# A change to a kernel

A Trainium2 kernel in Tile. Each change is traced through the code before it is run; then its result is given, and at the end why.

## The inputs

The reference program's inputs, by name, type and shape:

~~~text
x: float32 [4, 32, 128, 128]
L0_conv_key_w: float32 [1, 16, 16, 9, 2]
L0_conv_key_skip_w: float32 [1, 16]
L0_conv_key_skip_b: float32 [16]
L0_conv_query_w: float32 [1, 16, 16, 9, 2]
L0_conv_query_skip_w: float32 [1, 16]
L0_conv_query_skip_b: float32 [16]
L0_conv_value_w: float32 [1, 16, 16, 9, 2]
L0_conv_value_skip_w: float32 [1, 16]
L0_conv_value_skip_b: float32 [16]
L0_conv_proj_w: float32 [16, 1, 32, 17, 2]
L0_conv_proj_skip_w: float32 [16, 1]
L0_conv_proj_skip_b: float32 [1]
L0_conv_norm1_g: float32 [1]
L0_conv_norm1_b: float32 [1]
L0_conv_attn_norm_g: float32 [1]
L0_conv_attn_norm_b: float32 [1]
L0_conv_norm2_g: float32 [1]
L0_conv_norm2_b: float32 [1]
L0_conv_mixer_w1: float32 [1, 1, 32, 17, 2]
L0_conv_mixer_skip_w1: float32 [1, 1]
L0_conv_mixer_skip_b1: float32 [1]
L0_conv_mixer_norm_g1: float32 [1]
L0_conv_mixer_norm_b1: float32 [1]
L0_conv_mixer_w2: float32 [1, 1, 32, 17, 2]
L0_conv_mixer_skip_w2: float32 [1, 1]
L0_conv_mixer_skip_b2: float32 [1]
L0_conv_mixer_norm_g2: float32 [1]
L0_conv_mixer_norm_b2: float32 [1]
L0_conv_mixer_out_g: float32 [1]
L0_conv_mixer_out_b: float32 [1]
L0_ffn_W: float32 [128, 128]
L0_ffn_V: float32 [128, 128]
L0_ffn_gamma: float32 [128]
L0_ffn_beta: float32 [128]
L1_conv_bias: float32 [1, 32, 1, 1]
L1_conv_up_filter: float32 [1, 1, 12, 12]
L1_conv_dn_filter: float32 [1, 1, 12, 12]
L1_ffn_W: float32 [128, 128]
L1_ffn_V: float32 [128, 128]
L1_ffn_gamma: float32 [128]
L1_ffn_beta: float32 [128]
~~~

## The kernel

This version passes the check below. Parts that the changes do not touch are left out, as marked.

~~~python
from contextlib import ExitStack
import numpy as np
import concourse.bass as bass
import concourse.tile as tile
from concourse import mybir
from concourse._compat import with_exitstack
from concourse.masks import make_identity
F32 = mybir.dt.float32
AF = mybir.ActivationFunctionType
ALU = mybir.AluOpType
AX = mybir.AxisListType
PSUM = bass.MemoryType.PSUM
P = 128
NB, NT = 4, 32
# ... lines 15 to 26 left out
TM, TP = 4, 8
# ... lines 28 to 31 left out
SCALARS = [
    "proj_skip_b", "norm1_g", "norm1_b", "attn_norm_g", "attn_norm_b", "norm2_g", "norm2_b",
# ... lines 34 to 41 left out
C_SW = C_CR + 128
C_EH2 = C_SW + 256
C_DCB = C_EH2 + 128
# ... lines 45 to 53 left out
C_N = C_DB + NB
# ... lines 55 to 58 left out
def _constants():
# ... lines 60 to 83 left out
    c[0:32, C_EH2 : C_EH2 + 128] = sh.real
    c[32:64, C_EH2 : C_EH2 + 128] = -sh.imag
    c[64:128, C_EH2 : C_EH2 + 128] = c[0:64, C_EH2 : C_EH2 + 128]
# ... lines 87 to 117 left out
):
    nc = tc.nc
    mm = nc.tensor.matmul
    tt = nc.vector.tensor_tensor
    stt = nc.vector.scalar_tensor_tensor
    ts = nc.vector.tensor_scalar
    keep = ctx.enter_context(tc.tile_pool(name="keep", bufs=1))
    l0 = ctx.enter_context(ExitStack())
    first = l0.enter_context(tc.tile_pool(name="first", bufs=1))
    small = l0.enter_context(tc.tile_pool(name="small0", bufs=3))
    XA = keep.tile([P, NB, NT, P], F32, name="XA")
    WXY = keep.tile([P, 4 * P * TP * NB + 2048], F32, name="WXY")
    WX = WXY[:, : 4 * P * TP * NB].rearrange("p (o h n) -> p o h n", o=4, h=P)
    cst = first.tile([P, C_N], F32, name="cst")
    nc.scalar.dma_start(cst, consts)
    sc = keep.tile([P, N_SC], F32, name="sc")
    nc.scalar.dma_start(sc, scal.partition_broadcast(P))
    fw = keep.tile([P, 2, 258], F32, name="fw")
    nc.scalar.dma_start(fw, ffn)
    ident = keep.tile([P, P], F32, name="ident")
    make_identity(nc, ident)
    mean_mat = keep.tile([P, P], F32, name="mean_mat")
    nc.vector.memset(mean_mat, 1.0 / P)
    ones_col = keep.tile([P, 1], F32, name="ones_col")
    nc.vector.memset(ones_col, 1.0)
    neg_half = keep.tile([P, NG], F32, name="neg_half")
# ... lines 144 to 147 left out
    def scalar(name):
        o = len(HEAD_VECTORS) * NH + SCALARS.index(name)
        return sc[:, o : o + 1]
# ... lines 151 to 153 left out
    def per_head(v):
        return v.unsqueeze(2).broadcast_to([P, NH, NT])
    def per_token(v):
        return v.unsqueeze(1).broadcast_to([P, NH, NT])
    def halves(n, k):
        e = [n * i // k for i in range(k + 1)]
        return [slice(a, b) for a, b in zip(e, e[1:])]
    dcm = cst[:, C_DCM : C_DCM + 1]
# ... lines 162 to 175 left out
    def row_stats_of(st, j, t, batches=range(NB)):
        for b in batches:
            nc.vector.bn_stats(st[:, j * NB + b, :], XA[:, b, t, :])
    def affine(st, n, eps, tag):
        m, v = (sm([P, NG], k)[:, : n * NB] for k in ("ln_m", "ln_v"))
        r, o = (sm([P, NG], f"{tag}_{k}")[:, : n * NB] for k in "ro")
        row_stats(st[:, : n * NB], n * NB, m, v)
        rsqrt(r, v, eps, n * NB)
        stt(o, m, -1.0, r, ALU.mult, ALU.mult)
        return r, o
    def of_token(v, j):
        return lambda b: v[:, j * NB + b : j * NB + b + 1]
    class Inputs:
        def __init__(self, layer, own, *pools):
# ... lines 190 to 196 stand in the diff
            nc.vector.tensor_copy(self.t, p)
            self.stats = own.tile([P, NT, 6], F32, name=f"bn{layer}")
        def use(self, wk, ps_t, ps_w):
            self.wk, self.ps_t, self.ps_w = wk, ps_t, ps_w
        def normalised(self, t, r, n, vector=True):
            xn = self.wk.tile([P, NB, P], F32, tag="xn", name="xn")
            for b in range(NB):
                if vector and b % 2 == 0:
                    ts(xn[:, b, :], XA[:, b, t, :], r(b), n(b), ALU.mult, ALU.add)
                else:
                    nc.scalar.activation(xn[:, b, :], XA[:, b, t, :], AF.Identity, bias=n(b), scale=r(b))
            return xn
        def transposed(self, xn):
# ... lines 210 to 224 stand in the diff
        for out_, w, part, first_ in ((0, dr, 0, True), (0, ndi, 1, False), (1, di, 0, True), (1, dr, 1, False)):
            for b in range(NB):
                mm(p[32 * b : 32 * b + 32, out_, :], w, a1(part, b), start=first_, stop=not first_)
        return p
    def inverse_columns(g, ps, sb):
        Q = []
        p1 = [ps.tile([P, 4, P], F32, tag=f"inv1{k}", name="ps_inv1") for k in range(2)]
        for i in range(4):
            for k in range(2):
                for b in (0, 2, 1, 3):
                    q = slice(32 * b, 32 * b + 32)
                    mm(p1[b // 2][64 * (b % 2) : 64 * (b % 2) + 64, i, :], g(q, i, 1 - k),
                       cst[q, C_SW + 128 * k : C_SW + 128 * k + 128], start=(k == 0), stop=(k == 1))
        for k in range(2):
            t = sb.tile([P, 4, P], F32, tag=f"invq{k}", name="invq")
# ... lines 240 to 255 stand in the diff
    m2v = mw.tile([P, 2, KH], F32, name="m2v")
    YH = WXY[:, 12288:].rearrange("p (a k t) -> p a k t", k=KH, t=NT)
    Y3, H1 = YH[:, 0:3], YH[:, 3:6]
    f1B, r1B = (mw.tile([P, P], F32, name=k) for k in ("f1B", "r1B"))
    q1L = mw.tile([P, NT], F32, name="q1L")
    sg, nsg = (mw.tile([P, 1], F32, name=k) for k in ("sg", "nsg"))
    ones_sq = mw.tile([P, P], F32, name="ones_sq")
    nc.vector.memset(ones_sq, 1.0)
    att = l0.enter_context(ExitStack())
    aw = att.enter_context(tc.tile_pool(name="attw", bufs=1))
    KQ, WQ = 16, 9
    MQ = KQ * WQ
    HB = 16
# ... lines 269 to 285 left out
    psa = early.enter_context(tc.tile_pool(name="psa", bufs=2, space=PSUM))
    psb = early.enter_context(tc.tile_pool(name="psb", bufs=3, space=PSUM))
    ps1 = early.enter_context(tc.tile_pool(name="ps1", bufs=1, space=PSUM))
    def big(name):
        return psb.tile([P, 512], F32, tag="big", name=name)
    psc = ps1.tile([P, NH, NT], F32, name="psc")
    for b in range(NB):
        for t0 in range(0, NT, TC):
            nc.sync.dma_start(XA[:, b, t0 : t0 + TC, :], x[b, t0 : t0 + TC].rearrange("t h w -> h t w"))
    nc.gpsimd.memset(CTbd, 0.0)
    nc.gpsimd.tensor_copy(rep4, cst[:, C_ID : C_ID + 32].unsqueeze(1).broadcast_to([P, 4, 32]))
    wp = early.enter_context(tc.tile_pool(name="wprep", bufs=1))
    H = 32
    def weights():
        def sec(W, o, r, n):
            return W[:, o + r * n * NH : o + (r + 1) * n * NH].rearrange("p (k h) -> p k h", h=NH)
        def over(v, n):
            return v[:H].unsqueeze(1).broadcast_to([H, n, NH])
        def real_weights(W, a, b, n):
            ar, ai, br, bi = sec(W, a, 0, n), sec(W, a, 1, n), sec(W, b, 0, n), sec(W, b, 1, n)
            tt(ar, ar, br, ALU.add)
            stt(ai, bi, cst[:H, C_SIG : C_SIG + 1], ai, ALU.mult, ALU.add)
# ... lines 308 to 319 left out
        def transposed(W, n, name):
            p = big("ps_wt").rearrange("p (a w) -> p a w", w=H)
            for r in range(2):
                for j in range(n):
                    nc.tensor.transpose(p[:, n * r + j, :], W[:, r, 8 * j : 8 * j + 8].rearrange("p k h -> p (k h)"),
                                        ident[0:H, 0:H])
# ... lines 326 to 329 left out
        def pick(k):
            sel = wp.tile([P, NH, 32], F32, tag="sel", name="sel")
            nc.gpsimd.tensor_copy(sel, ident[:, 16 * k : 16 * k + 16].unsqueeze(2).broadcast_to([P, NH, 32]))
# ... lines 333 to 347 left out
        cl = cst[:H, C_CL : C_CL + 16].unsqueeze(2).broadcast_to([H, 16, NH])
# ... lines 349 to 365 left out
        for k in range(8):
            p = big("ps_mrep")[:, : 16 * WQ].rearrange("p (g a w) -> p g a w", g=4, w=WQ)
            for g, lhs in enumerate(pick(k)):
                mm(p[:, g], lhs, MT, start=True, stop=True)
            nc.scalar.copy(Mrep.rearrange("p g r (j k w) -> p g (r j) k w", k=8, w=WQ)[:, :, :, k, :], p)
# ... lines 371 to 377 left out
        tp = cst[:, C_TP : C_TP + 1]
# ... lines 379 to 382 left out
        ts(m2v[:, 0, 0:1], m2v[:, 0, 0:1], cst[:, C_HP : C_HP + 1], None, ALU.mult)
        ts(m2v[:, 1], m12[:, 1, 0], tp, None, ALU.mult)
        yield True
        for q in halves(2 * KH, 3):
            n = q.stop - q.start
            m1x = wp.tile([H, 22, KW], F32, tag="temp0", name="m1x")[:, :n]
            tt(m1x, m12[0:H, 0].rearrange("p r k -> p (r k)")[:, q].unsqueeze(2).broadcast_to([H, n, KW]),
               ident[0:H, 0:KW].unsqueeze(1).broadcast_to([H, n, KW]), ALU.mult)
            p = big("ps_m1")[:, : n * KW].rearrange("p (k w) -> p k w", w=KW)
            mm(p, ones_sq[0:H, :], m1x, start=True, stop=True)
            nc.scalar.copy(m1T.rearrange("p r k w -> p (r k) w")[:, q], p)
# ... lines 394 to 418 left out
        for k in range(8):
            lhs = pick(k)
            for g in (0, 2):
                p = big("ps_drep")[:, : 16 * KW].rearrange("p (g a w) -> p g a w", g=2, w=KW)
                for i in range(2):
                    mm(p[:, i], lhs[g + i], DT, start=True, stop=True)
                nc.scalar.copy(Drep[:, g : g + 2].rearrange("p g r (j k) w -> p g (r j) k w", k=8)[:, :, :, k, :], p)
            yield True
    with (
        tc.tile_pool(name="a1", bufs=2) as a1p,
        tc.tile_pool(name="sco", bufs=1) as sp,
    ):
        rv4 = WXY[:, 17536:18048].rearrange("p (b q t) -> p b q t", b=NB, q=4)
        factors = {}
        def stats(k):
            b, t0 = k // 2, HB * (k % 2)
            st = a1p.tile([P, HB, 6], F32, name="st")
            for i in range(HB):
                nc.vector.bn_stats(st[:, i, :], XA[:, b, t0 + i, :])
# ... lines 438 to 442 left out
            tt(rv4[:, b, :, t0 : t0 + HB], var.unsqueeze(1).broadcast_to([P, 4, HB]),
               r.unsqueeze(1).broadcast_to([P, 4, HB]), ALU.mult)
            factors[k] = r, nmr
        def normalise(k):
            b, t0 = k // 2, HB * (k % 2)
            r, nmr = factors.pop(k)
            for i in range(HB):
                u = XA[:, b, t0 + i, :]
# ... lines 451 to 454 left out
        def transform(k):
            b, t0 = k // 2, HB * (k % 2)
            if t0 == 0:
                pfs[b] = ps1.tile([P, NT, 16], F32, tag="pf", name="ps_pf")
            A1 = a1p.tile([P, HB, 130], F32, name="A1")
            for n, j in enumerate(range(0, HB, 3)):
                m = min(3, HB - j)
                p = psa.tile([P, 3, 130], F32, tag="st1", name="ps_st1")
                for i in range(m):
                    mm(p[:, i, :], XA[:, b, t0 + j + i, :], cst[:, C_E : C_E + 130], start=True, stop=True)
                if n % 2 == 0:
                    nc.vector.tensor_copy(A1[:, j : j + m, :], p[:, :m])
                else:
                    nc.scalar.copy(A1[:, j : j + m, :], p[:, :m])
                yield True
            dr, di, ndi = (cst[:, C_DW + 32 * i : C_DW + 32 * i + 32] for i in range(3))
            for part in range(2):
                for g in range(4):
                    half, r = divmod(g, 2)
                    w = (di if r else dr) if part == 0 else (dr if r else ndi)
                    mm(pfs[b][32 * g : 32 * g + 32, t0 : t0 + HB, :], w,
                       A1[:, :, 32 * part + 16 * half : 32 * part + 16 * half + 16], start=(part == 0), stop=(part == 1))
            p = big("ps_pr").rearrange("p (j k) -> p j k", k=32)
            for part in range(2):
                for half in range(2):
                    q = slice(64 * half, 64 * half + 64)
                    a = (A1[:, :, 64 + 32 * half : 96 + 32 * half] if part == 0 else
                         A1[:, :, 128:130].unsqueeze(2).broadcast_to([P, HB, 16, 2]))
                    mm(p[q], cst[:, C_CR + 64 * part : C_CR + 64 * part + 64], a, start=(part == 0), stop=(part == 1))
            dst = Rn[:, :, b * NT + t0 : b * NT + t0 + HB].rearrange("p h j -> p j h")
            if k % 2 == 0:
                nc.vector.tensor_copy(dst, p)
            else:
                nc.scalar.copy(dst, p)
            yield True
        def scores(b):
            FF = sp.tile([P, 2, 16, NT], F32, tag="KM", name="FF")
            Fe, F4 = FF[:, 0], FF[:, 1]
            nc.scalar.copy(Fe.rearrange("p k t -> p t k"), pfs.pop(b))
            nc.vector.transpose(F4.rearrange("p k w -> p (k w)"), Fe.rearrange("p k t -> p (k t)"))
            yield True
            for g in range(4):
                half, r = divmod(g, 2)
                q = slice(32 * g, 32 * g + 32)
                p = big("ps_fr")[:, : 16 * KW].rearrange("p (k w) -> p k w", w=KW)
                mm(p, rep4[q].rearrange("p h s -> p (h s)"), F4[q, :, :KW], start=True, stop=True)
                o = KH * r + 16 * half
                nc.scalar.copy(Frep[:, b, o : o + 16, :], p)
# ... lines 503 to 509 left out
            every = FK.unsqueeze(1).broadcast_to([P, 4, 2, MQ])
            tt(KM, Mrep[:, :, 0].unsqueeze(2).broadcast_to([P, 4, 2, MQ]), every, ALU.mult)
            yield True
            p = big("ps_fq")
            for k in range(3):
                nc.tensor.transpose(p[:96, 32 * k : 32 * k + 32], fk[0:32, 96 * k : 96 * k + 96], ident[0:32, 0:32])
            FQ = sp.tile([96, 3, 32], F32, tag="FQ", name="FQ")
            nc.scalar.copy(FQ, p[:96, :96].rearrange("p (k t) -> p k t", k=3))
# ... lines 518 to 524 left out
            for k in range(3):
                p = big("ps_kt").rearrange("p (g n) -> p g n", g=4)
                for g in range(4):
                    nc.tensor.transpose(p[:96, g], KM[:, g].rearrange("p r m -> p (r m)")[:, 96 * k : 96 * k + 96], ident)
                nc.scalar.copy(KT[:, k], p[:96])
# ... lines 530 to 536 left out
        next(prepare)
        stats(0)
        stats(1)
        before = None
        for k in range(2 * NB):
            normalise(k)
            if k + 2 < 2 * NB:
                stats(k + 2)
            for _ in transform(k):
                next(prepare, None)
                if before is not None:
                    next(before, None)
            if k % 2 == 1:
# ... lines 550 to 552 left out
                next(before)
        p = big("ps_s4")[:, :NB]
# ... lines 555 to 559 left out
        next(before, None)
        pg = big("pg")[:, :P]
        for h in range(32):
            mm(pg, Rn[:, h, :], Rn[:, h, :], start=(h == 0), stop=(h == 31))
            if h % 8 == 7:
                next(before, None)
        d4 = sp.tile([P, NB], F32, name="d4")
        tt(d4, s4, cst[:, C_DB : C_DB + NB], ALU.mult)
        nc.vector.tensor_reduce(sT, d4, AX.X, ALU.add)
        sd = sp.tile([P, NT], F32, name="sd")
        ts(sd, cst[:, C_ID : C_ID + 32], sT, None, ALU.mult)
        for b in range(NB):
            q = slice(32 * b, 32 * b + 32)
            nc.vector.tensor_copy(gram[q, :], pg[q, 32 * b : 32 * b + 32])
        p = big("ps_sl")[:, :NT]
        mm(p, cst[:, C_BO : C_BO + 128], sd, start=True, stop=True)
# ... lines 576 to 595 left out
        p = big("ps_pt").rearrange("p (g n) -> p g n", g=4)
        for g in range(4):
            nc.tensor.transpose(p[:, g], Pm[:, 4 * g : 4 * g + 4, :].rearrange("p h s -> p (h s)"), ident)
        tt(PTs[:, 0].rearrange("p g (b t) -> p g b t", b=NB), p.rearrange("p g (b t) -> p g b t", b=NB),
           s4.unsqueeze(1).unsqueeze(3).broadcast_to([P, 4, NB, NT]), ALU.mult)
# ... lines 601 to 609 left out
        tt(C, C, cst[:, C_ID : C_ID + 32], ALU.add)
        nc.vector.transpose(CT, C)
        for b in range(NB):
            q = slice(32 * b, 32 * b + 32)
# ... lines 614 to 619 left out
    psm = mixing.enter_context(tc.tile_pool(name="psm", bufs=2, space=PSUM))
    def mix():
        for k, w0 in enumerate(range(0, P, 4)):
            pt = psm.tile([P, 4, P], F32, name="pt")
            for i in range(4):
                nc.tensor.transpose(pt[:, i, :], XA[:, :, :, w0 + i].rearrange("p b t -> p (b t)"), ident)
            uT = mp.tile([P, 4, P], F32, name="uT")
            nc.scalar.copy(uT, pt)
# ... lines 628 to 630 left out
            dst = XA[:, :, :, w0 : w0 + 4].rearrange("p b t w -> p w (b t)")
            if k % 4 == 3:
                nc.vector.tensor_copy(dst, pm)
            else:
                nc.scalar.copy(dst, pm)
# ... lines 636 to 644 left out
    with tc.tile_pool(name="ps2f", bufs=2, space=PSUM) as ps2f:
        for q in halves(2 * KH, 3):
            n = q.stop - q.start
            p = ps2f.tile([P, 22, KW], F32, tag="cf", name="ps_cf")
            for b in range(NB):
                c = slice(32 * b, 32 * b + 32)
                mm(p[c, :n], CTbd[c, c], Frep[c, b, q], start=True, stop=True)
            nc.scalar.copy(FmT[:, q], p[:, :n])
# ... lines 653 to 655 left out
    with (
        tc.tile_pool(name="df", bufs=3) as dfp,
        tc.tile_pool(name="psy", bufs=1, space=PSUM) as psy,
    ):
        ys = [psy.tile([P, 16, KW], F32, name=f"ps_y{k}") for k in range(4)]
        for g in range(4):
            for b0 in (0, 2):
                next(mixed)
                next(mixed)
                df = []
                for b in (b0, b0 + 1):
                    t = dfp.tile([P, 2, 2, KH * KW], F32, name="df")
                    tt(t, Drep[:, g].rearrange("p x k w -> p x (k w)").unsqueeze(2).broadcast_to([P, 2, 2, KH * KW]),
                       Frep[:, b].rearrange("p (r k) w -> p r (k w)", r=2).unsqueeze(1).broadcast_to([P, 2, 2, KH * KW]),
                       ALU.mult)
                    df.append(t.rearrange("p x r (k w) -> p x r k w", w=KW))
                for k in range(4):
                    r, half = divmod(k, 2)
                    q = slice(16 * half, 16 * half + 16)
                    for x_ in range(2):
                        for b in (b0, b0 + 1):
                            c = slice(32 * b, 32 * b + 32)
                            mm(ys[k][c], PTs[:, 1 if (x_ == 1 and r == 0) else 0, g, c],
                               df[b - b0][:, x_, r ^ x_, q], start=(g == 0 and x_ == 0), stop=(g == 3 and x_ == 1))
                    if k % 2 == 1:
                        next(mixed)
        for k in range(4):
# ... lines 683 to 686 left out
            else:
                nc.scalar.copy(dst, ys[k])
# ... lines 689 to 691 left out
    with (
        tc.tile_pool(name="nrm", bufs=1) as np_,
        tc.tile_pool(name="ps3", bufs=1, space=PSUM) as ps3,
    ):
# ... lines 696 to 700 left out
        def weighted(o, t):
            c = np_.tile([P, KW], F32, tag="wc", name="wc")
            nc.vector.tensor_reduce(c, t.rearrange("p r k w -> p w (r k)"), AX.X, ALU.add)
            tt(c, c, cst[:, C_TW : C_TW + KW], ALU.mult)
# ... lines 705 to 715 left out
        var, v0, r1, s, a, f1, e1, k1, q1 = (one(k) for k in ("var", "v0", "r1", "s", "a", "f1", "e1", "k1", "q1"))
# ... lines 717 to 731 left out
        tt(s, r1, scalar("attn_norm_g"), ALU.mult)
# ... lines 733 to 737 left out
        tt(f1, a, scalar("mixer_skip_w1"), ALU.mult)
# ... lines 739 to 749 left out
        stt(HT[:, :, :, :KW], Ym, f1, GT, ALU.mult, ALU.add)
# ... lines 751 to 755 left out
        for v, dst in ((f1, f1B), (r1, r1B)):
            d = np_.tile([P, P], F32, tag="dg", name="dg")
            ts(d, ident, v, None, ALU.mult)
            p = ps3.tile([P, P], F32, tag="dg", name="ps_dg")
            mm(p, ones_sq, d, start=True, stop=True)
            nc.scalar.copy(dst, p)
        d = np_.tile([P, NT], F32, name="dq")
        ts(d, cst[:, C_ID : C_ID + 32], q1, None, ALU.mult)
        p = ps3.tile([P, NT], F32, tag="dq", name="ps_dq")
        mm(p, cst[:, C_BO : C_BO + 128], d, start=True, stop=True)
        nc.scalar.copy(q1L, p)
        nc.scalar.activation(sg, k1, AF.Gelu)
        ts(nsg, sg, -1.0, None, ALU.mult)
    att.close()
    inputs = None
# ... lines 771 to 784 stand in the diff
        ts(w2d, w2, 2.0, None, ALU.mult)
        tt(w2s, w2, w2, ALU.mult)
        chunks = NT // TM
        Z, SQ, Fz, G, gB, xin = {}, {}, {}, {}, {}, {}
        def pair(b0):
            return b0, b0 + 1
        def load(c, b0):
            t = m2.tile([P, 2, TM, P], F32, tag="xin", name="xin")
            for b in pair(b0):
                nc.sync.dma_start(t[:, b - b0], x[b, c * TM : (c + 1) * TM].rearrange("t h w -> h t w"))
            xin[c, b0] = t
        def first_mixer(c, b0, Q):
            if b0 == 0:
                Z[c] = m2.tile([P, NB, TM, P], F32, tag="Z", name="Z")
                SQ[c] = m2.tile([P, NB, TM, 2], F32, tag="SQ", name="SQ")
                nc.gpsimd.memset(SQ[c][:, 0:2, :, 1], 0.0)
            p2 = inverse_rows(Q, b0, ps4)
            for b in pair(b0):
                z = Z[c][:, b]
                for i in range(TM):
                    j = b * NT + c * TM + i
                    stt(z[:, i], XA[:, b, c * TM + i, :], f1B[:, j : j + 1], p2[b - b0][:, i], ALU.mult, ALU.add)
                nc.scalar.activation(z, z, AF.Gelu)
        def squares(c, b0):
            if b0 == 0:
                for b in pair(b0):
                    for i in range(TM):
                        junk = m2.tile([P, P], F32, tag="junk", name="junk")
                        nc.scalar.activation(junk, Z[c][:, b, i], AF.Square, bias=nsg, accum_out=SQ[c][:, b, i, 0:1])
                return
            st = m1.tile([P, 2 * TM, 2, 3], F32, tag="zst", name="zst")
            for b in pair(b0):
                for i in range(TM):
                    nc.vector.bn_stats(st[:, (b - b0) * TM + i].rearrange("p h s -> p (h s)"), Z[c][:, b, i])
            d = m1.tile([P, 2 * TM, 2], F32, tag="zd", name="zd")
            ts(d, st[:, :, :, 1], nsg, None, ALU.add)
            stt(d, d, P / 2.0, d, ALU.mult, ALU.mult)
            tt(SQ[c][:, b0 : b0 + 2].rearrange("p b t h -> p (b t) h"), d, st[:, :, :, 2], ALU.add)
        def transform(c):
            A = m1.tile([P, NB * TM, 64], F32, tag="A", name="A")
            for b0 in (0, 2):
                p = ps4.tile([P, 512], F32, tag="big", name="ps_st1").rearrange("p (t k) -> p t k", k=64)
                for b in pair(b0):
                    for t in range(TM):
                        mm(p[:, (b - b0) * TM + t, :], Z[c][:, b, t, :], cst[:, C_E : C_E + 64], start=True, stop=True)
                nc.scalar.copy(A[:, b0 * TM : (b0 + 2) * TM, :], p)
            pf = forward_cols(lambda r, b: A[:, b * TM : (b + 1) * TM, 32 * r : 32 * r + 32], TM * KH, ps4)
            Fz[c] = m2.tile([P, 2, TM, KH], F32, tag="Fz", name="Fz")
            nc.scalar.copy(Fz[c], pf.rearrange("p r (t k) -> p r t k", k=KH))
        def second_mixer(c):
            tr = slice(c * TM, (c + 1) * TM)
            sq = m1.tile([P, 2, TM, KH], F32, tag="sq", name="sq")
# ... lines 837 to 839 left out
            pq = m1.tile([P, 2, TM, KH], F32, tag="pq", name="pq")
            tt(pq, sq[:, 0].unsqueeze(1).broadcast_to([P, 2, TM, KH]),
               m2v.unsqueeze(2).broadcast_to([P, 2, TM, KH]), ALU.mult)
            parts = m1.tile([P, 3, TM], F32, tag="parts", name="parts")
            nc.vector.tensor_reduce(parts[:, 0:2], pq, AX.X, ALU.add)
            ts(parts[:, 2], Fz[c][:, 0, :, 16], dcm, None, ALU.mult)
            ps = ps4.tile([P, 512], F32, tag="big", name="ps_st")[:, : 5 * TM]
            mm(ps[:, : 3 * TM], cst[:, C_BO : C_BO + 128], parts.rearrange("p k t -> p (k t)"), start=True, stop=True)
            for b in range(NB):
                mm(ps[32 * b : 32 * b + 32, 3 * TM :], ones_sq[:, 0:32], SQ[c][:, b].rearrange("p t h -> p (t h)"),
                   start=True, stop=True)
            sa = m1.tile([P, 5 * TM], F32, tag="sa", name="sa")
            nc.vector.tensor_copy(sa, ps)
# ... lines 853 to 855 left out
            s2, s3, vm, d, al, ga, de = (
                m1.tile([P, TM], F32, tag=k, name=k) for k in ("s2", "s3", "vm", "d", "al", "ga", "de"))
            rsqrt(s2, v2, 1e-5, TM)
            pool = nc.gpsimd.tensor_tensor
            G[c] = m2.tile([P, TM, 3, KH], F32, tag="G3", name="G3")
            g1 = m1.tile([P, TM, KH], F32, tag="g1", name="g1")
            g2 = m1.tile([P, TM, KH], F32, tag="g2", name="g2")
            wr, wi = (m12[:, 1, r].unsqueeze(1).broadcast_to([P, TM, KH]) for r in range(2))
# ... lines 864 to 886 left out
            ex = m1.tile([P, NB, TM], F32, tag="ex", name="ex")
            tt(ex, cst[:, C_DCB : C_DCB + 128].rearrange("p (b t) -> p b t", b=NB)[:, :, :TM],
               ga.unsqueeze(1).broadcast_to([P, NB, TM]), ALU.mult)
            ps = ps4.tile([P, 512], F32, tag="big", name="ps_gb")[:, : NB * TM]
            mm(ps, ones_sq, ex.rearrange("p b t -> p (b t)"), start=True, stop=True)
            gB[c] = m2.tile([P, NB * TM], F32, tag="gB", name="gB")
            nc.scalar.copy(gB[c], ps)
            tt(al, s3, s2, ALU.mult)
            tt(al, al, q1L[:, tr], ALU.mult)
            tt(de, ga, mz, ALU.mult)
            ts(de, de, -1.0, bsum, ALU.mult, ALU.add)
            tt(de, de, q1L[:, tr], ALU.mult)
            tt(G[c], G[c], al.unsqueeze(2).unsqueeze(3).broadcast_to([P, TM, 3, KH]), ALU.mult)
# ... lines 900 to 909 stand in the diff
                    a = XA[:, b, t0 + i, :]
                    stt(a, p2[b - b0][:, i], r1B[:, j : j + 1], xi[:, b - b0, i], ALU.mult, ALU.add)
                    k = b * TM + i
                    stt(a, Z[c][:, b, i], gB[c][:, k : k + 1], a, ALU.mult, ALU.add)
        beside, stats, norm, xn, xt = {}, {}, {}, {}, {}
        def at(slot, f, *args):
            beside.setdefault(slot, []).append((f, args))
        def chunk_stats(c, b0):
            if b0 == 0:
                stats[c] = sm([P, TM * NB, 6], "f_st")
            for j in range(TM):
                row_stats_of(stats[c], j, c * TM + j, pair(b0))
        def chunk_norm(c):
# ... lines 923 to 934 stand in the diff
                at(g, chunk_stats, c, 0)
# ... lines 936 to 942 stand in the diff
        def of_H1(q, t, k):
            return H1[q, k, :, t].rearrange("p r k -> p (r k)")
        QI, steps = first_halves(of_H1, 0), None
        for c in range(chunks + 1):
            S = c - 1
            for slot in range(4):
                b0 = 2 * (slot % 2)
                if slot < 2 and c < chunks:
                    first_mixer(c, b0, QI)
# ... lines 952 to 961 stand in the diff
                if slot == 2:
                    if S >= 0:
                        residual(S, 0, QS_)
                    if c < chunks:
                        load(c, 0)
                        squares(c, 2)
                        transform(c)
# ... lines 969 to 980 stand in the diff
                for f, args in beside.pop(4 * c + slot, ()):
                    f(*args)
        for slot in sorted(beside):
            for f, args in beside[slot]:
                f(*args)
    l0.close()
    def sequential():
        nonlocal small
        small = ctx.enter_context(tc.tile_pool(name="small1", bufs=3))
        xtp = ctx.enter_context(tc.tile_pool(name="xtp", bufs=1))
        wk = ctx.enter_context(tc.tile_pool(name="wk", bufs=2))
        ups = ctx.enter_context(tc.tile_pool(name="ups", bufs=1))
        ps_s = ctx.enter_context(tc.tile_pool(name="ps_s", bufs=2, space=PSUM))
        ps_t = ctx.enter_context(tc.tile_pool(name="ps_t", bufs=2, space=PSUM))
        ps_u = ctx.enter_context(tc.tile_pool(name="ps_u", bufs=2, space=PSUM))
        ps_d = ctx.enter_context(tc.tile_pool(name="ps_d", bufs=1, space=PSUM))
        ps_w = ctx.enter_context(tc.tile_pool(name="ps_w", bufs=1, space=PSUM))
# ... lines 998 to 1002 left out
        class Ffn:
            def __init__(self, layer):
                self.w = fw[:, layer, 0:128]
                self.gamma, self.beta = fw[:, layer, 256:257], fw[:, layer, 257:258]
                p = ps_w.tile([P, 2, P], F32, tag="w", name="ps_wt")
                nc.tensor.transpose(p[:, 0, :], self.w, ident)
                nc.tensor.transpose(p[:, 1, :], fw[:, layer, 128:256], ident)
                self.t = xtp.tile([P, 2, P], F32, name=f"wvt{layer}")
                nc.vector.tensor_copy(self.t, p)
                self.stats = xtp.tile([P, NT, 6], F32, name=f"bn{layer}")
            def add_stats(self, t):
                p = ps_w.tile([P, NB, P], F32, tag="w", name="ps_wx")
                mm(p, self.t[:, 0, :], XT[:, :, t, :], start=True, stop=True)
                nc.vector.bn_stats(self.stats[:, t, :], p.rearrange("p b w -> p (b w)"))
            def batch_norm(self, layer):
                mv = xtp.tile([P, 2], F32, name=f"mv{layer}")
                nc.vector.bn_aggr(mv, self.stats.rearrange("p t s -> p (t s)"))
# ... lines 1020 to 1025 left out
                ts(diag, ident, s[:, 0:1], None, ALU.mult)
                p = ps_w.tile([P, P], F32, tag="w", name="ps_ws")
# ... lines 1028 to 1030 left out
                p2 = ps_w.tile([1, P], F32, tag="w", name="ps_bias")
                mm(p2, s[:, 1:2], ident, start=True, stop=True)
                self.bias = xtp.tile([1, P], F32, name=f"bias{layer}")
                nc.vector.tensor_copy(self.bias, p2)
# ... lines 1035 to 1045 left out
        def layer_norm_affine(t, eps):
            st = sm([P, NB, 6], "ln_st")
            for b in range(NB):
                nc.vector.bn_stats(st[:, b, :], XA[:, b, t, :])
# ... lines 1050 to 1054 left out
        def normalised(dst, t, r, n):
            for b in range(NB):
                ts(dst(b), XA[:, b, t, :], r[:, b : b + 1], n[:, b : b + 1], ALU.mult, ALU.add)
        def to_features(t, ffn_):
            r, n = layer_norm_affine(t, 1e-5)
            xn = wk.tile([P, NB, P], F32, tag="tmp", name="xn")
            normalised(lambda b: xn[:, b, :], t, r, n)
            p = ps_t.tile([P, NB, P], F32, tag="t", name="ps_xt")
            for b in range(NB):
                nc.tensor.transpose(p[:, b, :], xn[:, b, :], ident)
            nc.vector.tensor_copy(XT[:, :, t, :], p)
            ffn_.add_stats(t)
        def rows_of(y):
            p = ps_t.tile([P, NB, P], F32, tag="t", name="ps_y")
            for b in range(NB):
                nc.tensor.transpose(p[:, b, :], y[:, b, :], ident)
            return p
        f0, f1 = Ffn(0), Ffn(1)
# ... lines 1073 to 1077 left out
        with tc.tile_pool(name="stage", bufs=1) as stage:
# ... lines 1079 to 1094 left out
        def convolve(t):
            r, n = layer_norm_affine(t, 1e-6)
            ts(n, n, token_bias(t), None, ALU.add)
            normalised(lambda b: xp[:, b, PAD : PAD + P], t, r, n)
            for ph in range(4):
# ... lines 1100 to 1102 left out
                for i, e in enumerate(taps):
# ... lines 1104 to 1114 left out
            tt(XA[:, :, t, :], XA[:, :, t, :], p, ALU.add)
        prev = zero[:, :]
        for t in range(NT):
            y, prev = f0.chunk(t, prev)
            tt(XA[:, :, t, :], XA[:, :, t, :], rows_of(y), ALU.add)
            convolve(t)
            to_features(t, f1)
        f1.batch_norm(1)
        prev = zero[:, :]
        for t in range(NT):
            y, prev = f1.chunk(t, prev)
            res = wk.tile([P, NB, P], F32, tag="tmp", name="res")
            tt(res, XA[:, :, t, :], rows_of(y), ALU.add)
            nc.sync.dma_start(out[:, t].rearrange("b w c -> w b c"), res)
    def parallel():
        nonlocal small
        small = ctx.enter_context(tc.tile_pool(name="small1", bufs=3))
        xtp = ctx.enter_context(tc.tile_pool(name="xtp", bufs=1))
        wk = ctx.enter_context(tc.tile_pool(name="wk", bufs=2))
        ups = ctx.enter_context(tc.tile_pool(name="ups", bufs=1))
        ps_t = ctx.enter_context(tc.tile_pool(name="ps_t", bufs=2, space=PSUM))
        ps_w = ctx.enter_context(tc.tile_pool(name="ps_w", bufs=1, space=PSUM))
        turned = ctx.enter_context(tc.tile_pool(name="turned", bufs=1, space=bass.MemoryType.DRAM)).tile(
            [NT * NB, P, P], F32, name="turned")
        rest = WXY[:, 4 * P * TP * NB :]
# ... lines 1140 to 1142 left out
        class Recurrence(Inputs):
            @classmethod
            def over(cls, inputs):
                f = cls.__new__(cls)
                f.__dict__.update(inputs.__dict__)
                return f
            def scan(self, after=None):
                mv = xtp.tile([P, 2], F32, name=f"mv{self.layer}")
                nc.vector.bn_aggr(mv, self.stats.rearrange("p t s -> p (t s)"))
# ... lines 1152 to 1156 left out
                G = rest[:, 1024 : 1024 + QS * P].rearrange("p (q n) -> p q n", q=QS)
# ... lines 1158 to 1160 left out
                with tc.tile_pool(name="ps_s", bufs=1, space=PSUM) as ps_s:
                    def step(q, dst, prev, h):
# ... lines 1163 to 1165 left out
                        stt(p4, WX[:, :, h, :], s[:, 0:1], p4, ALU.mult, ALU.add)
                        nc.scalar.activation(dst, p4, AF.Sigmoid, bias=s[:, 1:2])
                        return dst
                    def tokens(v):
                        return v.rearrange("p (o n) -> p o n", o=4)
                    prev = [tokens(guess)] * QS
                    for k in range(WARM):
                        for q in range(QS):
# ... lines 1174 to 1177 left out
                            prev[q] = step(q, tokens(dst), prev[q], (q * LEN - WARM + k) % P)
                    nc.vector.tensor_copy(G[:, 0, NB:], last[:, : (NT - 1) * NB])
                    prev[0] = tokens(G[:, 0])
                    for i in range(LEN):
                        for q in range(QS):
                            h = q * LEN + i
                            if after is None:
                                y = WX[:, :, h, :]
                            else:
                                y = wk.tile([P, NT * NB], F32, tag=f"y{q}", name=f"y{q}")
                                ys[q, i] = y
                                y = tokens(y)
                            prev[q] = step(q, y, prev[q], h)
                        if after is not None and i > 0:
                            after(i - 1, [ys.pop((q, i - 1)) for q in range(QS)])
                    if after is not None:
                        after(LEN - 1, [ys.pop((q, LEN - 1)) for q in range(QS)])
                d = wk.tile([P, QS, NT * NB], F32, tag="d", name="d")
                tt(tokens(d[:, 0]), tokens(last), prev[QS - 1], ALU.subtract)
                for q in range(1, QS):
                    tt(tokens(d[:, q]), tokens(G[:, q]), prev[q - 1], ALU.subtract)
# ... lines 1199 to 1201 left out
            def rows(self, t):
                p = ps_t.tile([P, NB, P], F32, tag="t", name="ps_y")
                for b in range(NB):
                    nc.tensor.transpose(p[:, b, :], WX[:, t // TP, :, t % TP * NB + b], ident)
                return p
        f0 = Recurrence.over(inputs)
        f0.use(wk, ps_t, ps_w)
        f1 = Recurrence(1, xtp, wk, ps_t, ps_w)
# ... lines 1210 to 1213 left out
        nc.gpsimd.tensor_copy(shifts[:, PAD : PAD + P], ident)
        def by_taps(f, n):
            return f.rearrange("p b q -> p q b")[:, :n, :]
        with (
            tc.tile_pool(name="stage", bufs=1) as stage,
            tc.tile_pool(name="tiny", bufs=1) as tiny,
        ):
            for k, rows, cols in ((2, UR, UC), (3, DR, DC)):
# ... lines 1222 to 1224 left out
                    e0 = stage.tile([P, 12, P], F32, name="e0")
                    if up_:
                        e1 = stage.tile([P, 12, P], F32, name="e1")
                        nc.sync.dma_start(e0, up[0, r])
                        nc.sync.dma_start(e1, up[1, r])
                        if r == 0:
                            nc.gpsimd.tensor_copy(F[:, 0, :], e0[:, :, P // 2])
                            nc.gpsimd.tensor_copy(F[:, 1, :], e1[:, :, P // 2])
                        nc.gpsimd.tensor_tensor(e0, e0, e1, ALU.add)
                    else:
                        nc.sync.dma_start(e0, dn[r])
                        nc.gpsimd.tensor_copy(F[:, r, :], e0[:, :, P // 2])
                    nc.vector.tensor_reduce(rows[:, r, :], e0.rearrange("p b q -> p q b"), AX.X, ALU.add)
                fsq = tiny.tile([P, 3, 12], F32, tag="fsq", name="fsq")
# ... lines 1239 to 1245 stand in the diff
                total = tiny.tile([P, 2], F32, tag="total", name="total")
                nc.vector.tensor_reduce(total, sums, AX.X, ALU.add)
                rsum = tiny.tile([P, 2], F32, tag="rsum", name="rsum")
                nc.vector.tensor_reduce(rsum, F, AX.X, ALU.add)
                bound = tiny.tile([P, 1], F32, tag="bound", name="bound")
                tt(bound, total[:, 0:1], total[:, 0:1], ALU.mult)
                stt(bound, bound, FILTER_TOL * FILTER_TOL, total[:, 1:2], ALU.mult, ALU.mult)
                d = tiny.tile([P, 2, 12], F32, tag="fd", name="fd")
                tt(d, rsum.unsqueeze(2).broadcast_to([P, 2, 12]), sums[:, 0, :].unsqueeze(1).broadcast_to([P, 2, 12]),
                   ALU.mult)
                stt(d, F, total[:, 0:1], d, ALU.mult, ALU.subtract)
                tt(d, d, d, ALU.mult)
                ts(d, d, bound, None, ALU.is_le)
# ... lines 1259 to 1275 left out
        with (
            tc.tile_pool(name="cv", bufs=2) as cv,
            tc.tile_pool(name="cv3", bufs=3) as cv3,
            tc.tile_pool(name="ps_c1", bufs=1, space=PSUM) as ps_c1,
        ):
            XN, norm = {}, {}
            stats = {}
            def group_stats(tag, j, t):
                if j == 0:
                    stats[tag, t] = sm([P, TQ * NB, 6], tag)
                row_stats_of(stats[tag, t - j], j, t)
            def with_states(j, t):
                tt(XA[:, :, t, :], XA[:, :, t, :], f0.rows(t), ALU.add)
                group_stats("c_st", j, t)
            def input_norm(t0, n):
                st = stats.pop(("c_st", t0))
                r, o = affine(st, n, 1e-6, "c")
                for j in range(n):
                    k = slice(j * NB, j * NB + NB)
                    ts(o[:, k], o[:, k], token_bias(t0 + j), None, ALU.add)
                    norm[t0 + j] = of_token(r, j), of_token(o, j)
            def input_images(t):
                r, o = norm.pop(t)
                XN[t] = cv3.tile([P, NB, P], F32, tag="XN", name="XN")
                for b in range(NB):
                    if b % 2 == 0:
                        ts(XN[t][:, b, :], XA[:, b, t, :], r(b), o(b), ALU.mult, ALU.add)
                    else:
                        nc.scalar.activation(XN[t][:, b, :], XA[:, b, t, :], AF.Identity, bias=o(b), scale=r(b))
# ... lines 1305 to 1311 stand in the diff
                    fnorm[t0 + j] = of_token(r, j), of_token(o, j)
            def feature_rows(t):
                xn[t] = f1.normalised(t, *fnorm.pop(t))
# ... lines 1315 to 1321 stand in the diff
                    mm(p[:, b, :], XN[u // 2][:, (u % 2) * H2 + b, :], UR.rearrange("p r q -> p (r q)"),
                       start=True, stop=True)
                q = cv.tile([P, H2, 2 * P], F32, tag="q1", name="q1")
                nc.scalar.copy(q, p)
                return q
            def up_cols(q):
                U = cv3.tile([P, 2, H2, 2 * P], F32, tag="U", name="U")
                for s in range(2):
                    p = ps_c1.tile([P, H2, 2 * P], F32, tag=f"up2{s}", name="ps_up2")
                    mm(p, UC[:, s, :], q, start=True, stop=True)
                    above = cv.tile([P, H2, 2 * P], F32, tag="above", name="above")
                    nc.scalar.activation(above, p, AF.Relu, scale=1.0 - SLOPE)
                    stt(U[:, s], p, SLOPE, above, ALU.mult, ALU.add)
                return U
            def down_cols(U):
# ... lines 1337 to 1342 left out
                nc.scalar.copy(q, p)
                return q
            def down_rows(u, q):
# ... lines 1346 to 1349 left out
                a = XA[:, b : b + H2, t, :]
# ... lines 1351 to 1354 left out
            sizes = (1, 1, 2, *([TQ] * (NT // TQ - 1)))
            t0 = 0
            for n in sizes:
                last = 2 * t0 - 4
                for j in range(n):
                    at(last - 2 * (n - 1 - j), with_states, j, t0 + j)
                at(last + 1, input_norm, t0, n)
                for j in range(n):
                    at(2 * (t0 + j) - 1, input_images, t0 + j)
                t0 += n
            t0 = 0
            for n in sizes[::-1]:
                last = 2 * (t0 + n - 1) + 5
                for j in range(n):
# ... lines 1369 to 1375 stand in the diff
            for k in range(max(beside) + 1):
                if k == 0:
                    for f, args in beside.pop(0):
                        f(*args)
                if 0 <= k - 4 < units:
                    down_rows(k - 4, q3.pop(k - 4))
                if 0 <= k - 3 < units:
                    q3[k - 3] = down_cols(U.pop(k - 3))
                if 0 <= k - 1 < units:
                    U[k - 1] = up_cols(q1.pop(k - 1))
                if k < units:
                    q1[k] = up_rows(k)
                for f, args in beside.pop(k, ()):
                    f(*args)
        for i in range(0, LEN, 4):
            nc.sync.dma_start(XA[:, :, i : i + 4, :], turned.rearrange("n (q i) w -> n q i w", q=QS)[:, :, i : i + 4, :])
        with tc.tile_pool(name="outp", bufs=3) as outp:
            res = None
            def output(i, ys):
# ... lines 1395 to 1398 left out
                for q in range(QS):
                    nc.tensor.transpose(p[:, q, :], ys[q], ident)
                tt(res[:, :, i % 2, :], XA[:, :, i, :], p, ALU.add)
# ... lines 1402 to 1406 left out
            f1.scan(output)
        with tc.tile_pool(name="ps_c", bufs=1, space=PSUM) as ps_c:
# ... lines 1409 to 1414 left out
    if redo is None:
# ... lines 1416 to 1437 left out
def _layout(i):
# ... lines 1439 to 1450 left out
    def mirrored(o):
        m = o.copy()
# ... lines 1453 to 1491 left out
def kernel(**inputs):
# ... lines 1493 to 1496 left out
    for name, a in _layout(inputs).items():
# ... lines 1498 to 1504 left out
~~~

## The check

Each version is built for the chip and then run in the instruction-level simulator with its race detector on. The run must end, and the outputs must be finite and agree with the reference within bounds. A version can fail by a data race, a semaphore race, a deadlock, NaN or inf, wrong values, a read of memory that it has not written, or a refusal by the build. The simulator fills memory that was never written with NaN and refuses most reads of bytes that still belong to an earlier tile. Tile gives a tile its slot at its first write; tiles of one tag take their slots in the order in which the code first writes them, while other ready work may be reordered; a deadlock over slots is found when the kernel is built.

## Change 1, to the kernel above

~~~diff
--- before.py
+++ after.py
@@ -190,7 +190,7 @@
             self.layer = layer
             self.use(*pools)
             self.gamma, self.beta = fw[:, layer, 256:257], fw[:, layer, 257:258]
-            p = self.ps_w.tile([P, 2, P], F32, tag="w", name="ps_wt")
+            p = self.ps_w.tile([P, 512], F32, tag="big", name="ps_wt")[:, : 2 * P].rearrange("p (k n) -> p k n", k=2)
             nc.tensor.transpose(p[:, 0, :], fw[:, layer, 0:128], ident)
             nc.tensor.transpose(p[:, 1, :], fw[:, layer, 128:256], ident)
             self.t = own.tile([P, 2, P], F32, name=f"wvt{layer}")
@@ -210,15 +210,17 @@
             p = self.ps_t.tile([P, NB, P], F32, tag="t", name="ps_xt")
             for b in range(NB):
                 nc.tensor.transpose(p[:, b, :], xn[:, b, :], ident)
+            return p
+        def products(self, p):
             xt = self.wk.tile([P, NB, P], F32, tag="xt", name="xt")
             nc.scalar.copy(xt, p)
-            return xt
-        def products(self, t, xt):
-            w = self.ps_w.tile([P, NB, P], F32, tag="w", name="ps_wx")
-            mm(w, self.t[:, 0, :], xt, start=True, stop=True)
-            nc.vector.bn_stats(self.stats[:, t, :], w.rearrange("p b w -> p (b w)"))
+            w = self.ps_w.tile([P, 512], F32, tag="big", name="ps_wx")
+            mm(w, self.t[:, 0, :], xt.rearrange("p b h -> p (b h)"), start=True, stop=True)
+            return w
+        def keep(self, t, w):
+            nc.vector.bn_stats(self.stats[:, t, :], w)
             j = t % TP * NB
-            nc.scalar.copy(WX[:, t // TP, :, j : j + NB], w.rearrange("p b w -> p w b"))
+            nc.scalar.copy(WX[:, t // TP, :, j : j + NB], w.rearrange("p (b h) -> p h b", b=NB))
     def forward_cols(a1, n, ps):
         p = ps.tile([P, 512], F32, tag="big", name="ps_pf")[:, : 2 * n].rearrange("p (r n) -> p r n", r=2)
         dr, di, ndi = (cst[:, C_DW + 32 * i : C_DW + 32 * i + 32] for i in range(3))
@@ -240,16 +242,13 @@
             nc.scalar.copy(t, p1[k])
             Q.append(t)
         return Q
-    def inverse_rows(Q, b0, ps, more=None):
+    def inverse_rows(Q, b0, ps):
         out_ = []
         for b in (b0, b0 + 1):
             q = slice(64 * (b % 2), 64 * (b % 2) + 64)
             p2 = ps.tile([P, 512], F32, tag="big", name="ps_inv2").rearrange("p (i w) -> p i w", w=P)
-            mm(p2, cst[q, C_EH2 : C_EH2 + 128], Q[b0 // 2][q], start=True, stop=(more is None))
+            mm(p2, cst[q, C_EH2 : C_EH2 + 128], Q[b0 // 2][q], start=True, stop=True)
             out_.append(p2)
-        if more is not None:
-            for b, p2 in zip((b0, b0 + 1), out_):
-                mm(p2, *more(b), start=False, stop=True)
         return out_
     mw = l0.enter_context(tc.tile_pool(name="mixw", bufs=1))
     m12 = mw.tile([P, 2, 2, KH], F32, name="m12")
@@ -771,14 +770,14 @@
     with (
         tc.tile_pool(name="m1", bufs=1) as m1,
         tc.tile_pool(name="m2", bufs=2) as m2,
-        tc.tile_pool(name="ps4", bufs=4, space=PSUM) as ps4,
+        tc.tile_pool(name="ps4", bufs=5, space=PSUM) as ps4,
         tc.tile_pool(name="ps4s", bufs=1, space=PSUM) as ps4s,
         tc.tile_pool(name="psf", bufs=1, space=PSUM) as psf,
     ):
         if redo is not None:
-            inputs = Inputs(0, keep, m2, psf, psf)
-        gI = m1.tile([P, P], F32, name="gI")
-        ts(gI, ident, scalar("attn_norm_g"), None, ALU.mult)
+            inputs = Inputs(0, keep, m2, psf, ps4)
+        r1g = m1.tile([P, P], F32, name="r1g")
+        ts(r1g, r1B, scalar("attn_norm_g"), None, ALU.mult)
         bsum, w2d, w2s = (m1.tile([P, 1], F32, name=k) for k in ("bsum", "w2d", "w2s"))
         w2 = scalar("mixer_skip_w2")
         tt(bsum, scalar("mixer_out_b"), scalar("attn_norm_b"), ALU.add)
@@ -900,10 +899,18 @@
             stt(G[c], Y3[:, :, :, tr].rearrange("p r k t -> p t r k"), scalar("attn_norm_g"), G[c], ALU.mult, ALU.add)
             stt(G[c][:, :, 1, 16], de, dcm, G[c][:, :, 1, 16], ALU.mult, ALU.add)
             yield True
+        def with_tokens(c, b0):
+            xi = xin[c, b0]
+            for b in pair(b0):
+                for i in range(TM):
+                    t = c * TM + i
+                    k = b * NT + t
+                    nc.gpsimd.scalar_tensor_tensor(xi[:, b - b0, i], XA[:, b, t, :], r1g[:, k : k + 1], xi[:, b - b0, i],
+                                                   ALU.mult, ALU.add)
         def residual(c, b0, Q):
             t0 = c * TM
             xi = xin.pop((c, b0))
-            p2 = inverse_rows(Q, b0, ps4, lambda b: (gI, XA[:, b, t0 : t0 + TM, :]))
+            p2 = inverse_rows(Q, b0, ps4)
             for b in pair(b0):
                 for i in range(TM):
                     j = b * NT + t0 + i
@@ -923,12 +930,15 @@
             r, o = affine(stats.pop(c), TM, 1e-5, "f")
             for j in range(TM):
                 norm[c * TM + j] = of_token(r, j), of_token(o, j)
+        wx = {}
         def token_rows(t):
-            xn[t] = inputs.normalised(t, *norm.pop(t), vector=False)
+            xn[t] = inputs.normalised(t, *norm.pop(t), vector=(t >= NT - TM))
         def token_columns(t):
             xt[t] = inputs.transposed(xn.pop(t))
         def token_products(t):
-            inputs.products(t, xt.pop(t))
+            wx[t] = inputs.products(xt.pop(t))
+        def token_kept(t):
+            inputs.keep(t, wx.pop(t))
         if inputs is not None:
             for c in range(chunks):
                 g = 4 * c + 7
@@ -936,7 +946,7 @@
                 at(g + 1, chunk_stats, c, 2)
                 at(g + 1, chunk_norm, c)
                 for j in range(TM):
-                    for i, f in enumerate((token_rows, token_columns, token_products)):
+                    for i, f in enumerate((token_rows, token_columns, token_products, token_kept)):
                         at(g + 2 + j + i, f, c * TM + j)
         def first_halves(g, t0):
             return inverse_columns(lambda q, i, k: g(q, t0 + i, slice(k, k + 2)), ps4s, m2)
@@ -952,10 +962,12 @@
                 if slot == 0:
                     if S >= 0:
                         next(steps)
+                        with_tokens(S, 0)
                 if slot == 1:
                     if S >= 0:
                         for _ in steps:
                             pass
+                        with_tokens(S, 2)
                         QS_ = first_halves(lambda q, t, k: G[S][q, t, k, :].rearrange("p r k -> p (r k)"), 0)
                     if c < chunks:
                         squares(c, 0)
@@ -969,12 +981,11 @@
                         steps = second_mixer(c)
                         next(steps)
                 if slot == 3:
-                    if c < chunks:
-                        next(steps)
                     if S >= 0:
                         residual(S, 2, QS_)
                     if c < chunks:
                         load(c, 2)
+                        next(steps)
                         next(steps)
                         if c + 1 < chunks:
                             QI = first_halves(of_H1, (c + 1) * TM)
@@ -1239,7 +1250,7 @@
                 tt(fsq[:, 0, :], F[:, 0, :], F[:, 1, :], ALU.add)
                 tt(fsq[:, 1:3, :], F, F, ALU.mult)
                 tt(fsq[:, 1, :], fsq[:, 1, :], fsq[:, 2, :], ALU.add)
-                p = ps_w.tile([P, 2, 12], F32, tag="w", name="ps_f")
+                p = ps_w.tile([P, 2, 12], F32, tag="big", name="ps_f")
                 mm(p, mean_mat, fsq[:, 0:2, :], start=True, stop=True)
                 sums = tiny.tile([P, 2, 12], F32, tag="sums", name="sums")
                 ts(sums, p, float(P), None, ALU.mult)
@@ -1305,7 +1316,7 @@
             def complete(j, t):
                 group_stats("f_st", j, t)
                 nc.sync.dma_start(turned[t * NB : (t + 1) * NB].rearrange("b h w -> h b w"), XA[:, :, t, :])
-            fnorm, xn, xt = {}, {}, {}
+            fnorm, xn, xt, wx = {}, {}, {}, {}
             def feature_norm(t0, n):
                 r, o = affine(stats.pop(("f_st", t0)), n, 1e-5, "f")
                 for j in range(n):
@@ -1315,7 +1326,9 @@
             def feature_columns(t):
                 xt[t] = f1.transposed(xn.pop(t))
             def feature_products(t):
-                f1.products(t, xt.pop(t))
+                wx[t] = f1.products(xt.pop(t))
+            def feature_kept(t):
+                f1.keep(t, wx.pop(t))
             def up_rows(u):
                 p = ps_c1.tile([P, H2, 2 * P], F32, tag="up1", name="ps_up1")
                 for b in range(H2):
@@ -1369,7 +1382,7 @@
                     at(2 * (t0 + j) + 5, complete, j, t0 + j)
                 at(last + 1, feature_norm, t0, n)
                 for j in range(n):
-                    for i, f in enumerate((feature_rows, feature_columns, feature_products)):
+                    for i, f in enumerate((feature_rows, feature_columns, feature_products, feature_kept)):
                         at(last + 2 + 2 * j + i, f, t0 + j)
                 t0 += n
             q1, U, q3 = {}, {}, {}
~~~

### Trace

1. Hunks in diff order.
- `Inputs.__init__`: `ps_wt` becomes a `[P, 512]` tile of tag `big`, viewed as `[P, 2, P]`.
- `transposed` returns the PSUM tile. `products` copies it to `xt`, multiplies into a `big` tile and returns that. `keep` does the statistics and the copy to `WX`.
- `inverse_rows` loses `more`, so each `p2` has one matmul with start and stop.
- Pools: `ps4` goes from 4 to 5 bufs, and `Inputs` takes `ps4` for `ps_w`. `gI` becomes `r1g = r1B * attn_norm_g`.
- New `with_tokens` on GpSimd; `residual` drops its second matmul.
- Four stages `token_rows`, `token_columns`, `token_products`, `token_kept`, and partly vector normalisation for t >= 28.
- `with_tokens` is called in slots 0 and 1. In slot 3 one `next(steps)` moves behind `residual` and `load`.
- `ps_f` gets tag `big`. The features of layer 1 also get a fourth stage.

2. PSUM space. Before: `ps4` 4, `ps4s` with `inv10` and `inv11` 2, `psf` with `t` and `w` 2, total 8 banks. After: 5 + 2 + 1 (`t` only) = 8. In `parallel`, `ps_w` has one printed tag, now `big`, in place of `w`, so the count stays the same. Other uses of `ps_w` there would lie in left-out lines, which are not guessed at.

3. Shapes. `xt` is `[P, 4, 128]`, seen as `[P, 512]`; output `w` is `[P, 512]` fp32, exactly 2 KiB, one bank. `w.rearrange("p (b h) -> p h b", b=NB)` gives `[P, 128, 4]`, and `WX[:, t // TP, :, j : j + NB]` is `[P, 128, 4]`. The column order b*128+h matches the old `p b w` view. The `ps_wt` view is 256 columns as `[P, 2, 128]`, equal to `self.t`.

4. Does a method called `keep` hide the pool `keep`? It lives in the class namespace; `Inputs(0, keep, m2, psf, ps4)` is evaluated outside the class and finds the pool. `Recurrence.over` copies instance attributes only (`layer`, `t`, `stats`, ...), so `f0.keep` stays the method; `f1` is built by `Inputs.__init__`, which sets no attribute `keep`.

5. Arithmetic of the residual. Old: p2 = inverse + diag(g)·XA, then a = p2·r1B[j] + xi. New: xi += XA·(r1B·g)[k], then a = p2·r1B[j] + xi. `k = b * NT + t` with `t = c * TM + i` equals `j = b * NT + t0 + i`, at most 127, inside the `[P, 128]` tile. `r1g` is written by `ts` before the loop, from `r1B` filled in the earlier block. The sums agree up to fp32 rounding.

6. Is `XA` still the old value when `with_tokens` reads it, and is `xin` loaded? Take S=0: `load(0, 0)` runs in slot 2, `load(0, 2)` in slot 3 of c=0. `with_tokens(0, 0)` is slot 0 of c=1 and `with_tokens(0, 2)` slot 1. `residual(0, 0)` writes XA in slot 2, `residual(0, 2)` in slot 3. A middle chunk repeats this; for S=7, c=8 runs slots 0 to 3 under `S >= 0`. `xin` has 2 bufs: (S,0) is popped before `load(c, 0)` and (S,2) before `load(c, 2)`. DMA write, Pool read and write, and Vector read all touch tracked tiles, so semaphores are generated for each edge.

7. Operand legality of `nc.gpsimd.scalar_tensor_tensor`: `xi`, `XA` and `r1g` are SBUF, so the rule in the Trainium skill's GPSIMD Engine Reference that GpSimd cannot touch PSUM is kept. Output and second input are the identical pattern, element on element. Each Q7 core serves the same 16 partitions for input and output, so the warning about consecutive Pool instructions crossing cores does not apply to these. The Trainium skill does not say whether the Pool engine accepts this particular two-op form. This stays an open risk of a refusal.

8. `inverse_rows` with one matmul: start=True, stop=True over the full bank. The PSUM page's rule that a group's first matmul carries `first_mm` holds; no second group accumulates there.

9. Slots of the beside work. c=0: g=7. `token_rows(0)` 9, columns 10, products 11, kept 12. Slot 11's list starts with products(0), columns(1), rows(2), so tag `t` in `psf` (1 buf) is copied before the next transpose. Slot 12 starts with kept(0), products(1), columns(2), rows(3). Slot 14 starts with kept(2), products(3), then columns of t=4, appended by c=1; the order holds across chunks. Last chunk, g=35: rows 37 to kept 43, run by `sorted(beside)`.

10. A `wx` tile is held from the end of one slot to the end of the next. In slot 2 the main work writes two `p2`, two `ps_st1`, `ps_pf`. Could five `big` slots stall for ever? In code order no more than `wx` plus two or three of these are live at once, each read out promptly. Even if slots rotated, `keep` needs only its finished matmul, and it can be issued earlier as ready work. No cycle follows.

11. `keep` writes `WX`, whose o=3 part (columns 12288 to 16383) overlaps `Y3` and part of `H1`. Tokens 24 to 31 write there. `token_kept(24)` is slot 4*6+7+2+3 = 36. `Y3` is last read by `second_mixer(7)`, drained in slot 33; `H1` by `first_halves` in slot 27. Tokens up to 23 end below 12288. The overlap is ordered.

12. Steps count: slot 2 one `next`, slot 3 two, slot 0 one, slot 1 drains. The number of advances is unchanged. No printed line of `residual(S, 2)` needs the moved step; `G[S]` and `gB[S]` were completed in slot 1.

13. Layer 1: `ps_w` has one buffer. For equal groups kept(j) is at last+5+2j and products(j+1) at last+6+2j. The tail differs: t0=24, n=4 gives last=59; t0=28, n=2 gives last=63; t0=30, n=1 gives 65. Slot 67 has products(26) and then products(28), while kept(26) is in slot 68. Is this a slot deadlock? The matmul of 28 waits for the release of 26's bank, which needs `bn_stats` and a scalar copy. Both depend only on the matmul of 26, not on 28. They are ready and on other engines, so they can go first.

14. Slot 68 also has columns 27, 29 and 30 against two `t` buffers. The third waits for the copy of 27, which needs an `xt` slot, freed by the matmul of 26. The order 26, 28, 27, 29, 30 is the same in tags `xn`, `t`, `xt` and `big`, so each wait points to an earlier token and no cycle arises.

15. Vector normalisation for t >= 28: batches 0 and 2 by `ts` x·r + n, the others by Identity with the same scale and bias. All four slices of `xn` are written before the transposes.

16. Weighing: no certain fault appears. The riskiest new accesses are the Pool operation of step 7, whose operand memories are all SBUF, and the single `big` buffer in the tail, closed because `keep` depends only on its own matmul. The forecast is a pass, with a build refusal or a slot deadlock as the remaining risks.

Verdict before the run: it passes the check (chance of passing: 79 in 100).

### Result

The version was refused by the build.

~~~text
ValueError: I-2556: Engine Pool is invalid for TensorScalarPtr instruction. Must be DVE. A scalar_tensor_tensor runs only on the Vector engine (DVE), and the compiler refuses the program. Use nc.vector.scalar_tensor_tensor
  line 1515, in kernel: kernel_body(tc, *args)
  line 1448, in kernel_body: _network(*args, redo)
  line 965, in _network: with_tokens(S, 0)
  line 908, in with_tokens: nc.gpsimd.scalar_tensor_tensor(xi[:, b - b0, i], XA[:, b, t, :], r1g[:, k : k + 1], xi[:, b - b0, i],
~~~

## Trying a fix

Step 7 left this refusal open: I-2556 rejects the Pool `TensorScalarPtr` that line 908's `nc.gpsimd.scalar_tensor_tensor` makes. Pool can get the product and sum as two `tensor_tensor` calls, the form printed for `e0`; `XA` can hold the product, since `residual` overwrites it unread.

~~~diff
--- before.py
+++ after.py
@@ -903,9 +903,8 @@
             xi = xin[c, b0]
             for b in pair(b0):
-                for i in range(TM):
-                    t = c * TM + i
-                    k = b * NT + t
-                    nc.gpsimd.scalar_tensor_tensor(xi[:, b - b0, i], XA[:, b, t, :], r1g[:, k : k + 1], xi[:, b - b0, i],
-                                                   ALU.mult, ALU.add)
+                k = b * NT + c * TM
+                u = XA[:, b, c * TM : (c + 1) * TM, :]
+                nc.gpsimd.tensor_tensor(u, u, r1g[:, k : k + TM].unsqueeze(2).broadcast_to([P, TM, P]), ALU.mult)
+                nc.gpsimd.tensor_tensor(xi[:, b - b0], xi[:, b - b0], u, ALU.add)
         def residual(c, b0, Q):
             t0 = c * TM
~~~

Both operations are plain `tensor_tensor` calls on SBUF, so the refused form is gone and the sum is unchanged up to rounding. No tile is added. `XA` of chunk S now holds products until `residual(S, b0)` replaces them; the statistics run after that, and `first_mixer` reads another chunk. Remaining risks are the broadcast operand on Pool and a slot deadlock among the `big` tiles that the refusal hid; both look small. Chance of passing: 84 in 100.

The patched version passed the check.

The run confirms that the build accepts both Pool `tensor_tensor` calls, broadcast operand included, and that the values stay within bounds; the patched version was not run on a chip. The patch cures the fault and keeps the product and the sum on GpSimd. It gives up the fused form and the read-only use of `XA` in `with_tokens`, which now waits as a writer. No other printed line issues the refused form.

## Why change 1 failed

The deciding rule is a matter of opcode and engine: a `scalar_tensor_tensor` runs only on the Vector engine, whatever its operands. It comes from the build's message. Before the change, TensorE formed the product of `XA` and `attn_norm_g` as the second matmul of `inverse_rows`, with `gI`, and the first `stt` of `residual` multiplied it by `r1B`; every printed `scalar_tensor_tensor` went through `stt = nc.vector.scalar_tensor_tensor`, so Pool never received the form.

On a chip. The build refuses this version, so no program exists and nothing reaches a chip.

The trace in hindsight. Step 7 stood at the right line and left it open. It checked that the operands are in SBUF and that the cores keep to their own partitions, and step 16 then let the SBUF operands carry the pass. Legal memory was taken as legal opcode on that engine.

The printed code held a warning, though not a proof: the printed Pool compute calls are `memset`, `tensor_copy` and `tensor_tensor`, with `pool = nc.gpsimd.tensor_tensor` beside them.

Step 14 holds: `feature_columns` for token 27 is at 59 + 2 + 6 + 1 = 68, for 29 at 63 + 2 + 2 + 1 = 68, and for 30 at 65 + 2 + 1 = 68. The rows stand one slot earlier and the products one slot later, so the order 26, 28, 27, 29, 30 is the same for all four tags. The patched version built and passed, so the slot deadlock that step 16 kept as a risk did not occur.

To carry over. When a change moves an operation to another engine, check that the engine accepts that very instruction form, apart from its operands; `scalar_tensor_tensor` is refused on Pool, while `tensor_tensor` with `ALU.mult` and with `ALU.add` on the SBUF operands here is accepted there.
